# A change to a kernel

A Trainium2 kernel in raw Bass. Each change is traced through the code before it is run; then its result is given, and at the end why.

## The inputs

From the reference program:

~~~python
kernel_name = 'mk_prb_d1_jaxref_r4_4aa810'
~~~

The reference program's inputs, by name, type and shape:

~~~text
L0_attn_hidden_states: float32 [4, 1024, 512]
L0_attn_Wq: float32 [512, 2048]
L0_attn_bq: float32 [2048]
L0_attn_Wcmp: float32 [512, 1]
L0_attn_bcmp: float32 [1]
L0_attn_Wk: float32 [512, 128]
L0_attn_bk: float32 [128]
L0_attn_Wv: float32 [512, 128]
L0_attn_bv: float32 [128]
L0_attn_Wlk: float32 [512, 2048]
L0_attn_blk: float32 [2048]
L0_attn_Wlv: float32 [512, 2048]
L0_attn_blv: float32 [2048]
L0_attn_qn_w: float32 [128]
L0_attn_kn_w: float32 [128]
L0_attn_Wo: float32 [2048, 512]
L0_attn_bo: float32 [512]
L0_ffn_input2: float32 [512, 512]
L0_ffn_scale: float32 []
L0_ffn_scale1: float32 []
~~~

## The kernel

This version passes the check below. Parts that the changes do not touch are left out, as marked.

~~~python
from contextlib import ExitStack
import concourse.bass as bass
from concourse import mybir
F32 = mybir.dt.float32
F32R = mybir.dt.float32r
BF16 = mybir.dt.bfloat16
F8 = mybir.dt.float8e4
ALU = mybir.AluOpType
ACT = mybir.ActivationFunctionType
NB, SEQ, HID, NH, D = 4, 1024, 512, 16, 128
NT = SEQ // 128
KT = HID // 128
NG = NH // 2
NU = NB * NG * NT
NTT = NB * NT
NEG = -1e30
GONE = -3e38
BIG = 3.4e38
RMS_EPS = 128 * 1e-6
SQD = float(D) ** 0.5
XR, QR = 4, 2
C_ID, C_MK, C_MG, C_SEL, C_M32, C_N = 0, 128, 512, 640, 672, 704
AHEAD = 9
FIRST_TILES = 7
FIRST, LAST = -AHEAD, NU + 6
SIGNALS = (
    "tr qk v s pt c wo xt bc et kv ct ff "
    "kscale hi_qk p sq el es put_v hi_c wohi hi_x b8 ew put_et css hi_ck c8 "
    "lo_qk rs raw t1 krest add ngr mc m8 ttr mr nm lo_c acc wolo bs ba xv xn wl dg lo_x "
    "eg re wm init nb cke cm crest cadd cks lo_ck bl rsc isc wk tab rs0 "
    "r4 rstd ckp norm t2 sh split bo bo0 ones newck e8 s8 sub sqs qb qd qs qn q8 "
    "d_c d_s d_g d_3 d_t d_kv d_w0 d_w1 d_k0 d_k1 d_ko d_q0 d_q1 d_v0 d_v1 d_h d_b0 d_b1 d_xs d_i0 d_i1 d_is "
    "d_r0 d_r1 d_r2 d_r3 d_r4 d_r5 d_r6 d_r7 "
    "d_a0 d_a1 d_a2 d_a3 d_a4 d_a5 d_a6 d_a7 d_o0 d_o1 d_o2 d_o3 d_o4 d_o5 d_o6 d_o7"
).split()
def units_of(u):
    return [u] if u % 8 == 0 else [u - 1, u] if u % 2 == 0 else [u, u - 1]
def width(u):
    return 32 * (u % 8 + 1)
def nloc(u):
    return 128 if u % 8 == 0 else 256
def first_key(u):
    return 128 if u % 8 == 0 else 0
def pblocks(u):
    return ([0] if u % 8 == 0 else [0, 1]) + ([2] if u % 8 < 4 else [2, 3])
def unit_at(s, lag):
    return s - lag if 0 <= s - lag < NU else None
def tile_base(t):
    return t - AHEAD if t < 8 else 64 * (t // 8 - 1) + 9 + 7 * (t % 8)
LAGS = {"stats": (0, 0, 0), "power": (0, 0, 0), "norm": (1, 1, 1), "turn": (2, 2, 3), "hi": (2, 2, 3), "lo": (2, 2, 3),
        "max": (2, 2, 3), "ew": (3, 3, 4), "wm": (3, 3, 4), "et": (3, 4, 6), "park": (3, 3, 4)}
BLOCK_LAGS = {"kv": (4, 5, 7), "put": (4, 5, 7), "rope": (5, 5, 7), "turn": (6, 7, 9), "hi": (6, 7, 9), "lo": (6, 7, 9)}
def tile_at(s, stage):
    for t in range(NTT):
        if tile_base(t) + LAGS[stage][min(t // 4, 2)] == s:
            return t
    return None
def block_at(s, stage):
    for k in range(NTT // 4):
        if tile_base(4 * k + 3) + BLOCK_LAGS[stage][min(k, 2)] == s:
            return k
    return None
def ffn_base(t):
    return 10 + 7 * t if t < 8 else tile_base(t) + 5
FFN_ORDER = sorted(range(NTT), key=ffn_base)
def ffn_pos(t):
    return FFN_ORDER.index(t)
def ffn_at(s, lag):
    for t in range(NTT):
        if ffn_base(t) + lag == s:
            return t
    return None
def weight_chunks():
    out = [("w", 0, c, c - AHEAD) for c in range(6)]
    for s in range(64):
        gi, i = s // 8, s % 8
        if i == 4:
            out += [("o", gi, 0, s), ("o", gi, 1, s)]
        if i != 4 and i != 7 and gi + 1 < NG:
            out.append(("w", gi + 1, i if i < 4 else i - 1, s))
    return out
CHUNKS = weight_chunks()
KEPT = 16 * 2 * 6
LANDED = []
for _q, (_kind, _, _c, _) in enumerate(CHUNKS):
    LANDED.append((LANDED[_q - 2] if _q >= 2 else 0) + (2 if _kind == "w" and _c < 4 else 1))
def w_index(gi, c):
    return gi * 6 + c
def o_index(gi, c):
    return gi * 2 + c
def build(nc, x, Wq, bq, Wcmp, bcmp, Wk, bk, Wv, bv, Wlk, blk, Wlv, blv, qnw, knw, Wo, bo,
          W2, sc0, sc1, consts, tabs, ctabs, out):
    ctx = ExitStack()
    def sb(name, shape, dt=F32):
        return ctx.enter_context(nc.sbuf_tensor(name, shape, dt))
    def ps(name, shape):
        return ctx.enter_context(nc.psum_tensor(name, shape, F32))
    with ctx:
        S = {name: ctx.enter_context(nc.semaphore("s_" + name)) for name in SIGNALS}
# ... lines 100 to 121 left out
        P = sb("P", [128, 2, 2, 512])
# ... lines 123 to 132 left out
        xt = sb("xt", [128, XR, 512])
        q8 = sb("q8", [128, QR, 512], BF16)
# ... lines 135 to 139 left out
        w2q = sb("w2q", [128, KT, 512], BF16)
        et = sb("et", [128, KT, 128])
# ... lines 142 to 151 left out
        xs = nc.dram_tensor("xs", (NTT, 2, 128, 512), F32, kind="Internal").ap()
        kept = nc.dram_tensor("kept", (NG, 6, 2, 128, 512), F32, kind="Internal").ap()
        kepto = nc.dram_tensor("kepto", (NG, 2, 2, 128, 512), F32, kind="Internal").ap()
        inis = nc.dram_tensor("inis", (NTT, 128, 512), F32, kind="Internal").ap()
# ... lines 156 to 158 left out
        wm = sb("wm", [128, 32])
# ... lines 160 to 176 left out
        bT = ps("bT", [128, 512])
        bS2 = ctx.enter_context(nc.psum_tensor("bS", [128, 2, 512], F32))
        bS = [bS2[:, 0], bS2[:, 1]]
        bP = [ps("bP0", [128, 512]), ps("bP1", [128, 512])]
        bY = ps("bY", [128, 512])
        ident = cst[:, C_ID:C_ID + 128]
        def flat(ap):
            return ap.rearrange("p a b c -> p (a b c)")
        def pair(ap):
            return ap.rearrange("p a b -> p (a b)")
        def f32(ap):
            return ap.bitcast(F32)
        def rows(t):
            return acc[:, t, :] if t < 8 else ini[:, t % 2, :]
        def rows_loaded(e, t):
            if t < 8:
                e.wait_ge(S["d_a%d" % t], 16)
            else:
                e.wait_ge(S["d_i%d" % (t % 2)], 16 * ((t - 8) // 2 + 3))
        def slot8(t):
            return min(t, NT)
        def bc(ap, n):
            return ap.rearrange("(a n) -> a n", a=1).broadcast_to([128, n])
        def qk_of(w, u):
            p = 2 - u % 2
            return w[:, :, 0:p + 1:p, :]
        def logits_of(t):
            return (bY if t >= FIRST_TILES else bS[1])[:, 0:128]
        def bias_of(u, h):
            n = 2 * (u // 8 % NG) + h
            return blT[:, n:n + 1]
        def mask_of(u):
            a = C_MK + 128 * (u % 8 > 0 and u % 2 == 0)
            return cst[:, a:a + nloc(u)]
        def w_halves(gi, c):
            w = gi % 2
            if c < 4:
                return wh[:, w, c, 0:512], wl[:, w, c, 0:512]
            k0 = 2 * (c - 4)
            return wh[:, w, k0:k0 + 2, 512:768], wl[:, w, k0:k0 + 2, 512:768]
        def kept_of(g, c, n):
            return kept[g, c, n] if c < 4 else kept[g, c, n].rearrange("p (k n) -> p k n", k=2)
        def weights_there(e, gi, parts):
            if gi < NG:
                e.wait_ge(S["split"], w_index(gi, parts[-1]) + 1)
            else:
                e.wait_ge(S["d_%s%d" % ("q" if parts[0] == 0 else "v", gi % 2)], 32 * len(parts) * (gi // 2 - 3))
        def wo_there(e, gi):
            if gi < NG:
                e.wait_ge(S["wolo"], o_index(gi, 1) + 1)
            else:
                e.wait_ge(S["d_h"], 64 * (gi - NG + 1))
        def run_sync(e):
# ... lines 230 to 251 left out
            def keep(gi, c):
                e.wait_ge(S["split"], w_index(gi, c) + 1)
                for n, half in enumerate(w_halves(gi, c)):
                    e.dma_start(kept_of(gi, c, n), f32(half)).then_inc(S["d_k%d" % (gi % 2)], 16)
            def keep_wo(gi, c):
                e.wait_ge(S["wolo"], o_index(gi, c) + 1)
                e.dma_start(kepto[gi, c, 0], f32(woh[:, c, :])).then_inc(S["d_ko"], 16)
                e.dma_start(kepto[gi, c, 1], f32(wol[:, c, :])).then_inc(S["d_ko"], 16)
            def fetch_w(gi, c):
                if c == 0:
                    e.wait_ge(S["qk"], 8 * (gi - 1))
                    e.wait_ge(S["v"], 8 * (gi - 1))
                    for w in range(2):
                        e.wait_ge(S["d_k%d" % w], KEPT * NG // 2)
                landed = S["d_%s%d" % ("q" if c < 4 else "v", gi % 2)]
                for n, half in enumerate(w_halves(gi, c)):
                    e.dma_start(f32(half), kept_of(gi % NG, c, n)).then_inc(landed, 16)
            def fetch_wo(gi):
                e.wait_ge(S["wo"], 8 * gi)
                e.wait_ge(S["d_ko"], 16 * 4 * NG)
                for c in range(2):
                    e.dma_start(f32(woh[:, c, :]), kepto[gi % NG, c, 0]).then_inc(S["d_h"], 16)
                    e.dma_start(f32(wol[:, c, :]), kepto[gi % NG, c, 1]).then_inc(S["d_h"], 16)
            def load_bias(gi):
                g = gi % NG
                if gi >= 2:
                    e.wait_ge(S["raw"], 8 * (gi - 1))
                for j, w in enumerate((bq, blk)):
                    for h in range(2):
                        o = g * 256 + h * 128
                        src = w[o:o + 128].rearrange("(a d) -> a d", a=1).broadcast_to([128, 128])
                        e.dma_start(br[:, gi % 2, h, j, :], src).then_inc(S["d_b%d" % (gi % 2)], 16)
            def load_acc(t):
                i = t % 8
                if t < 8:
                    e.dma_start(acc[:, i, :], x[0, i * 128:(i + 1) * 128, :]).then_inc(S["d_a%d" % i], 16)
                    return
                e.wait_ge(S["d_is"], 16 * (t - 7))
                e.wait_ge(S["d_o%d" % i], 16 * (t // 8))
                e.dma_start(acc[:, i, :], inis[t]).then_inc(S["d_a%d" % i], 16)
            def load_w2(kt):
                if kt >= 2:
                    e.wait_ge(S["c8"], kt - 1)
                e.dma_start(ini[:, kt % 2, :], W2[kt * 128:(kt + 1) * 128, :]).then_inc(S["d_i%d" % (kt % 2)], 16)
            def load_ini(t):
                if t < 10:
                    e.wait_ge(S["c8"], KT)
                else:
                    e.wait_ge(S["d_is"], 16 * (t - 9))
                e.dma_start(ini[:, t % 2, :], x[t // 8, (t % 8) * 128:(t % 8 + 1) * 128, :]).then_inc(
                    S["d_i%d" % (t % 2)], 16)
            def park_ini(t):
                e.wait_ge(S["init"], ffn_pos(t) + 1)
                e.dma_start(inis[t], ini[:, t % 2, :]).then_inc(S["d_is"], 16)
            def park_x(t):
                e.wait_ge(S["lo_x"], t + 1)
                e.dma_start(xs[t, 0], pair(f32(xsh[:, :, :]))).then_inc(S["d_xs"], 16)
                e.dma_start(xs[t, 1], pair(f32(xsl[:, :, :]))).then_inc(S["d_xs"], 16)
            def fetch_x(t):
                u = t // 8 * 64 - 8 + t % 8
                e.wait_ge(S["qk"], u + 1)
                e.wait_ge(S["v"], u + 1)
                e.wait_ge(S["d_xs"], 32 * (t - 7))
                e.dma_start(pair(f32(xh[:, t % 8])), xs[t, 0]).then_inc(S["d_r%d" % (t % 8)], 16)
                e.dma_start(pair(f32(xl[:, t % 8])), xs[t, 1]).then_inc(S["d_r%d" % (t % 8)], 16)
            def store(u):
                b, i = u // 64, u % 8
                if b == 0:
                    e.wait_ge(S["bo0"], i + 1)
                else:
                    e.wait_ge(S["acc"], u + 1)
                e.dma_start(out[b, i * 128:(i + 1) * 128, :], acc[:, i, :]).then_inc(S["d_o%d" % i], 16)
# ... lines 324 to 350 left out
            e.dma_start(blT[:, :], blv.rearrange("(h d) -> d h", d=128),
                        allow_slow_non_contiguous=True).then_inc(S["d_3"], 16)
            qnext = 6
            for s in range(FIRST, LAST):
# ... lines 355 to 358 left out
                if tile_at(s, "park") is not None and tile_at(s, "park") >= 8:
                    park_x(tile_at(s, "park"))
                if u6 is not None and (u6 // 8) % 8 == 7 and s < NU:
                    store(u6)
                if u8 is not None and (u8 // 8) % 8 == 7 and u8 + 8 < NU:
                    load_acc(u8 // 64 * 8 + 8 + u8 % 8)
                if u2 is not None and (u2 // 8) % 8 == 7 and u2 + 8 < NU:
                    fetch_x(u2 // 64 * 8 + 8 + u2 % 8)
                while qnext < len(CHUNKS) and CHUNKS[qnext][3] <= s + 1:
                    load_chunk(qnext)
                    qnext += 1
                for kind, gi, c, split_at in CHUNKS:
                    if kind == "w" and max(split_at, 0) + 2 == s:
                        keep(gi, c)
                    if kind == "o" and split_at + 1 == s:
                        keep_wo(gi, c)
                if s >= 56 and s % 8 < 6 and s // 8 + 1 < NU // 8:
                    fetch_w(s // 8 + 1, s % 8)
                if s % 8 == 6 and 0 < s // 8 + 1 < NU // 8:
                    load_bias(s // 8 + 1)
                if 2 <= s < 2 + KT:
                    load_w2(s - 2)
                t = ffn_at(s, 5)
                if t is not None and t >= 8:
                    park_ini(t)
                t = tile_at(s + 1, "stats")
                if t is not None and t >= 8:
                    load_ini(t)
            for u in range(NU - 7, NU):
                store(u)
            for i in range(NT):
                e.wait_ge(S["d_o%d" % i], 16 * NB)
        def run_tensor(e):
            free = {"T": None, "Y": None, "V": None}
            def x_there(u):
                if u < 8:
                    e.wait_ge(S["lo_x"], u + 1)
                elif u // 8 % NG == 0:
                    e.wait_ge(S["d_r%d" % (u % 8)], 32 * (u // 64))
            def proj_qk(u, half):
                gi, i, w = u // 8, u % 8, u // 8 % 2
# ... lines 400 to 411 left out
                if half == 1:
                    last.then_inc(S["qk"], 1)
            def proj_v(u):
                gi, i, w = u // 8, u % 8, u // 8 % 2
                if free["V"]:
                    e.wait_ge(S["lo_c"], free["V"])
                if i == 0:
                    weights_there(e, gi, (4, 5))
                x_there(u)
                for kt in range(KT):
# ... lines 422 to 425 left out
                    last = e.matmul(bVC[:, 0:256], al, b, start=False, stop=kt == KT - 1)
                last.then_inc(S["v"], 1)
            def tr(u):
                e.wait_ge(S["kscale"], u + 1)
                if free["T"]:
                    e.wait_ge(S[free["T"][0]], free["T"][1])
                for k in range(4):
                    last = e.transpose(bT[:, k * 128:(k + 1) * 128], raw[:, u % 2, k // 2, k % 2, :], ident)
                last.then_inc(S["tr"], 1)
                free["T"] = ("lo_qk", u + 1)
            def scores(u, h):
                b, i, C = u // 64, u % 8, width(u)
                if h == 0:
                    e.wait_ge(S["lo_qk"], u + 1)
                    if u == 0:
                        e.wait_ge(S["eg"], FIRST_TILES)
                    if b == 0 and i % 4 == 0:
                        e.wait_ge(S["lo_ck"], i // 4 + 1)
                    if i % 4 == 0 and b:
                        e.wait_ge(S["newck"], 2 * b - 1 + i // 4)
                if u >= 1:
                    e.wait_ge(S["es"], 2 * (u - 1) + h + 1)
                a, b_ = first_key(u), 256 + C
                q_, ql_ = qkh[:, h, 0, :], qkl[:, h, 0, :]
                kh = qkh[:, h, 1:5, :].rearrange("p a c -> p (a c)")[:, a:b_]
                kl = qkl[:, h, 1:5, :].rearrange("p a c -> p (a c)")[:, a:b_]
                e.matmul(bS[h][:, a:b_], q_, kh, start=True, stop=False)
                e.matmul(bS[h][:, a:b_], q_, kl, start=False, stop=False)
                e.matmul(bS[h][:, a:b_], ql_, kh, start=False, stop=True).then_inc(S["s"], 1)
            def turn_p(u, h):
                a = 2 * u + h
                e.wait_ge(S["norm"], a + 1)
                if a >= 2:
                    e.wait_ge(S["p"], a - 1)
                for n, k in enumerate(pblocks(u)):
                    last = e.transpose(bP[h][:, n * 128:(n + 1) * 128], P[:, u % 2, h, k * 128:(k + 1) * 128], ident)
                last.then_inc(S["pt"], 1)
            def values(u, h):
                b, i = u // 64, u % 8
                ts_ = units_of(u)
                if h == 0:
                    e.wait_ge(S["p"], 2 * u + 2)
                    e.wait_ge(S["put_v"], min(u + 3, NU))
                    if u + 3 >= NU:
                        e.wait_ge(S["lo_c"], u)
                    if i % 4 == 0:
                        e.wait_ge(S["css"], 2 * b + i // 4 + 1)
                    for n in range(i // 4 + 1):
                        c = slice((len(ts_) + n) * 128, (len(ts_) + n + 1) * 128)
                        e.matmul(bVC[:, 256:512], cv[:, b % 2, n, :], pt[:, :, c], start=n == 0, stop=False)
                dst = bVC[:, 256 + h * 128:384 + h * 128]
                for n, t in enumerate(ts_):
                    last = e.matmul(dst, v_[:, t % 4, h, :], pt[:, h, n * 128:(n + 1) * 128],
                                    start=False, stop=n == len(ts_) - 1 and h == 1)
                last.then_inc(S["c"], 1)
                free["V"] = u + 1
            def out_proj(u, h):
                if h == 0:
                    e.wait_ge(S["lo_c"], u + 1)
                    e.wait_ge(S[free["Y"][0]], free["Y"][1])
                    if u % 8 == 0:
                        wo_there(e, u // 8)
# ... lines 488 to 491 left out
                if h == 1:
                    last.then_inc(S["wo"], 1)
                    free["Y"] = ("acc", u + 1)
            def turn_x(t):
                e.wait_ge(S["xn"], t + 1)
                if free["T"]:
                    e.wait_ge(S[free["T"][0]], free["T"][1])
                for kt in range(KT):
                    last = e.transpose(bT[:, kt * 128:(kt + 1) * 128], xt[:, t % XR, kt * 128:(kt + 1) * 128], ident)
                last.then_inc(S["xt"], 1)
                free["T"] = ("lo_x", t + 1)
            def logits(t):
                e.wait_ge(S["dg"], t + 1)
                if t >= FIRST_TILES:
                    e.wait_ge(S[free["Y"][0]], free["Y"][1])
                    free["Y"] = ("eg", t + 1)
                elif t:
                    e.wait_ge(S["eg"], t)
                e.matmul(logits_of(t), minus1[:, :], dg[:, :], start=True, stop=True).then_inc(S["bc"], 1)
            def entries(t):
                e.wait_ge(S["wm"], t + 1)
                if free["Y"]:
                    e.wait_ge(S[free["Y"][0]], free["Y"][1])
                for kt in range(KT):
                    last = e.matmul(bY[:, kt * 32:(kt + 1) * 32], xt[:, t % XR, kt * 128:(kt + 1) * 128], wm[:, :],
                                    start=True, stop=True)
                last.then_inc(S["et"], 1)
                free["Y"] = ("put_et", t + 1)
            def ckv(k):
                e.wait_ge(S["put_et"], 4 * k + 4)
                e.wait_ge(S[free["Y"][0]], free["Y"][1])
                if k == 0:
                    e.wait_ge(S["d_kv"], 16 * 4)
                    e.wait_ge(S["nb"], 1)
                for kt in range(KT):
                    e.matmul(bY[:, 0:256], et[:, kt, :], wkv[:, kt, :], start=kt == 0, stop=False)
                e.matmul(bY[:, 0:256], minus1[0:1, :], bkv[:, :], start=False, stop=True).then_inc(S["kv"], 1)
                free["Y"] = ("css", k + 1)
            def turn_ck(k):
                e.wait_ge(S["cks"], k + 1)
                e.wait_ge(S[free["T"][0]], free["T"][1])
                e.transpose(bT[:, 0:128], ckr[:, 0:128], ident).then_inc(S["ct"], 1)
                free["T"] = ("lo_ck", k + 1)
            def ffn(t):
                e.wait_ge(S["q8"], 4 + ffn_pos(t) + 1)
                e.wait_ge(S[free["Y"][0]], free["Y"][1])
                for kt in range(KT):
                    last = e.matmul(bY[:, :], q8[:, ffn_pos(t) % QR, kt * 128:(kt + 1) * 128], w2q[:, kt, :],
                                    start=kt == 0, stop=kt == KT - 1)
                last.then_inc(S["ff"], 1)
                free["Y"] = ("init", ffn_pos(t) + 1)
            e.wait_ge(S["d_c"], 16)
            for s in range(FIRST, 0):
                if tile_at(s, "turn") is not None:
                    turn_x(tile_at(s, "turn"))
                    logits(tile_at(s, "turn"))
                if tile_at(s, "et") is not None:
                    entries(tile_at(s, "et"))
                if block_at(s, "kv") is not None:
                    ckv(block_at(s, "kv"))
            for s in range(LAST):
                u0, u1, u2, u3, u4, u5 = (unit_at(s, lag) for lag in range(6))
                if u0 is not None:
                    proj_qk(u0, 0)
                if block_at(s, "turn") is not None:
                    turn_ck(block_at(s, "turn"))
                if tile_at(s, "turn") is not None:
                    turn_x(tile_at(s, "turn"))
                if u2 is not None:
                    scores(u2, 0)
                    scores(u2, 1)
                if block_at(s, "kv") is not None:
                    ckv(block_at(s, "kv"))
                if tile_at(s, "et") is not None:
                    entries(tile_at(s, "et"))
                if ffn_at(s, 3) is not None:
                    ffn(ffn_at(s, 3))
                if u4 is not None:
                    values(u4, 0)
                    values(u4, 1)
                if tile_at(s, "turn") is not None:
                    logits(tile_at(s, "turn"))
                if u0 is not None:
                    proj_qk(u0, 1)
                if u1 is not None:
                    tr(u1)
                if u5 is not None:
                    out_proj(u5, 0)
                    out_proj(u5, 1)
                if u3 is not None:
                    turn_p(u3, 0)
                    turn_p(u3, 1)
                if u1 is not None:
                    proj_v(u1)
        def run_scalar(e):
            def hi_qk(u):
                e.wait_ge(S["tr"], u + 1)
                if u >= 1:
                    e.wait_ge(S["s"], 2 * (u - 1) + 2)
                e.activation(qk_of(qkh, u), bT[:, :].rearrange("p (h k c) -> p h k c", h=2, k=2),
                             ACT.Copy).then_inc(S["hi_qk"], 1)
            def put_p(u, h):
                n = len(pblocks(u)) * 128
                e.wait_ge(S["pt"], 2 * u + h + 1)
                if u >= 1:
                    e.wait_ge(S["c"], 2 * (u - 1) + h + 1)
                e.activation(pt[:, h, 0:n], bP[h][:, 0:n], ACT.Copy).then_inc(S["p"], 1)
            def squares(u):
                e.wait_ge(S["raw"], u + 1)
                if u >= 1:
                    e.wait_ge(S["sqs"], u)
                e.activation(sq[:, :, 0:128], raw[:, u % 2].rearrange("p a b c -> p (a b) c"), ACT.Square).then_inc(S["sq"], 1)
            def kscale(u):
                e.wait_ge(S["r4"], u + 1)
                e.wait_ge(S["add"], u + 1)
                e.wait_ge(S["krest"], u + 1)
                for h in range(2):
                    k_ = raw[:, u % 2, h, 1, :]
                    last = e.activation(k_, k_, ACT.Copy, scale=r4[:, u % 4, 2 * h + 1:2 * h + 2])
                last.then_inc(S["kscale"], 1)
            def exp_l(u, h):
                pl = P[:, u % 2, h, 0:nloc(u)]
                e.wait_ge(S["nm"], u + 1)
                e.activation(pl, pl, ACT.Exp, scale=r4[:, u % 4, 2 * h:2 * h + 1], bias=nm[:, u % 4, h, 1:2],
                             accum_out=su[:, u % 4, h, 1:2]).then_inc(S["el"], 1)
            def exp_8(u, h):
                e.wait_ge(S["nm"], u + 1)
                if u >= 2:
                    e.wait_ge(S["mr"], 2 * (u - 2) + 2)
                    e.wait_ge(S["s8"], u - 1)
                e.activation(e8[:, u % 2, h, :], mm[:, u % 4, h, 0:8], ACT.Exp, scale=r4[:, u % 4, 2 * h:2 * h + 1],
                             bias=nm[:, u % 4, h, 0:1]).then_inc(S["e8"], 1)
            def exp_s(u, h):
                C = width(u)
                e.wait_ge(S["nm"], u + 1)
                if u >= 2:
                    e.wait_ge(S["sub"], u - 1)
                e.activation(es[:, u % 2, h, 0:C], bS[h][:, 256:256 + C], ACT.Exp,
                             scale=r4[:, u % 4, 2 * h:2 * h + 1], bias=nm[:, u % 4, h, 0:1]).then_inc(S["es"], 1)
            def put_v(u):
                e.wait_ge(S["v"], u + 1)
                if u >= 3:
                    e.wait_ge(S["c"], 2 * (u - 3) + 2)
                e.activation(pair(v_[:, u % 4]), bVC[:, 0:256], ACT.Copy).then_inc(S["put_v"], 1)
            def hi_c(u):
                e.wait_ge(S["c"], 2 * u + 2)
                if u >= 2:
                    e.wait_ge(S["wo"], u - 1)
                if u == 0:
                    e.wait_ge(S["bl"], 1)
                for h in range(2):
                    last = e.activation(ch[:, u % 2, h, :], bVC[:, 256 + h * 128:384 + h * 128], ACT.Identity,
                                        bias=bias_of(u, h))
                last.then_inc(S["hi_c"], 1)
            def hi_wo(q):
                gi, c = CHUNKS[q][1:3]
                e.wait_ge(S["d_w%d" % (q % 2)], 16 * LANDED[q])
                if gi >= 1:
                    e.wait_ge(S["wo"], 8 * gi)
                    e.wait_ge(S["d_ko"], 64 * gi)
                e.activation(woh[:, c, :], wr[:, q % 2, :], ACT.Copy).then_inc(S["wohi"], 1)
            def hi_x(t):
                e.wait_ge(S["xt"], t + 1)
                if t >= 9:
                    e.wait_ge(S["d_xs"], 32 * (t - 8))
                dst = xh[:, t] if t < 8 else xsh[:, :, :]
                e.activation(pair(dst), bT[:, :], ACT.Copy).then_inc(S["hi_x"], 1)
            def cast_x(t):
                if t >= 8:
                    e.wait_ge(S["qd"], KT + (ffn_pos(t - 1) + 1 if t > 8 else 0))
                if t == 0:
                    e.wait_ge(S["isc"], 1)
                e.activation(a8[:, slot8(t), :], bT[:, :], ACT.Copy, scale=isc[:, 0:1], saturate=False)
                e.activation(b8[:, slot8(t), :], bT[:, :], ACT.Copy, scale=isc[:, 2:3],
                             saturate=False).then_inc(S["b8"], 1)
            def cast_w2(kt):
                e.wait_ge(S["d_i%d" % (kt % 2)], 16 * (kt // 2 + 1))
                if kt:
                    e.wait_ge(S["qd"], kt)
                e.activation(a8[:, NT, :], ini[:, kt % 2, :], ACT.Copy, scale=isc[:, 1:2], saturate=False)
                e.activation(b8[:, NT, :], ini[:, kt % 2, :], ACT.Copy, scale=isc[:, 3:4], saturate=False).then_inc(S["c8"], 1)
            def diagonal(t):
                e.wait_ge(S["wl"], t + 1)
                if t == 0:
                    e.wait_ge(S["d_c"], 16)
                if t >= 1:
                    e.wait_ge(S["bc"], t)
                e.activation(dg[:, :], ident, ACT.Copy, scale=smt[:, t % 2, 2:3]).then_inc(S["dg"], 1)
            def exp_w(t):
                e.wait_ge(S["eg"], t + 1)
                if t >= 2:
                    e.wait_ge(S["wm"], t - 1)
                e.activation(eg[:, t % 2, :], eg[:, t % 2, :], ACT.Exp, scale=-1.0, bias=smt[:, t % 2, 3:4], accum_out=smt[:, t % 2, 4:5])
                e.activation(smt[:, t % 2, 5:6], smt[:, t % 2, 2:3], ACT.Exp, bias=smt[:, t % 2, 3:4]).then_inc(S["ew"], 1)
            def put_et(t):
                e.wait_ge(S["et"], t + 1)
                if t >= 4:
                    e.wait_ge(S["kv"], t // 4)
                e.activation(et[:, :, (t % 4) * 32:(t % 4 + 1) * 32], bY[:, 0:128].rearrange("p (k c) -> p k c", k=KT),
                             ACT.Copy).then_inc(S["put_et"], 1)
            def put_kv(k):
                b = k // 2
                e.wait_ge(S["kv"], k + 1)
                if k >= 1:
                    e.wait_ge(S["ct"], k)
                    e.wait_ge(S["css"], k)
                e.activation(ckr[:, :], bY[:, 0:128], ACT.Copy)
                if b >= 2:
                    e.wait_ge(S["c"], 2 * (64 * (b - 1) - 1) + 1)
                e.activation(cv[:, b % 2, k % 2, :], bY[:, 128:256], ACT.Copy)
                e.activation(junk[:, :], bY[:, 0:128], ACT.Square, accum_out=sm[:, 12:13]).then_inc(S["css"], 1)
            def hi_ck(k):
                b = k // 2
                e.wait_ge(S["ct"], k + 1)
                if b >= 2:
                    e.wait_ge(S["newck"], 2 * (b - 1))
                c = slice((k % 2) * 128, (k % 2 + 1) * 128)
                if b == 0:
                    dst = qkh[:, :, 3 + k % 2, :]
                    src = bT[:, 0:128].unsqueeze(1).broadcast_to([128, 2, 128])
                else:
                    dst, src = ckh[:, c], bT[:, 0:128]
                e.activation(dst, src, ACT.Copy).then_inc(S["hi_ck"], 1)
# ... lines 715 to 721 left out
                if tile_at(s, "ew") is not None:
                    exp_w(tile_at(s, "ew"))
# ... lines 724 to 728 left out
                if tile_at(s, "et") is not None:
                    put_et(tile_at(s, "et"))
# ... lines 731 to 734 left out
                if tile_at(s, "ew") is not None:
                    exp_w(tile_at(s, "ew"))
# ... lines 737 to 743 left out
                if tile_at(s, "et") is not None:
                    put_et(tile_at(s, "et"))
# ... lines 746 to 773 left out
        def run_vector(e):
            def put_qk(u):
                e.wait_ge(S["qk"], u + 1)
                if u % 8 == 0:
                    e.wait_ge(S["d_b%d" % (u // 8 % 2)], 64 * (u // 16 + 1))
                if u >= 2:
                    e.wait_ge(S["tr"], u - 1)
                e.tensor_tensor(flat(raw[:, u % 2]), bQK[:, :], flat(br[:, u // 8 % 2]), ALU.add).then_inc(S["raw"], 1)
            def rope_a(u):
                e.wait_ge(S["raw"], u + 1)
                if u >= 1:
                    e.wait_ge(S["add"], u)
                else:
                    e.wait_ge(S["tab"], 1)
                e.tensor_tensor(t1[:, :, :, :], raw[:, u % 2, :, :, 0:64],
                                tA[:, :, u % 8, :].unsqueeze(1).broadcast_to([128, 2, 2, 64]), ALU.mult).then_inc(S["t1"], 1)
            def sum_qk(u):
                e.wait_ge(S["sq"], u + 1)
                if u == 0:
                    e.wait_ge(S["ones"], 1)
                if u >= 4:
                    e.wait_ge(S["r4"], u - 3)
                e.tensor_reduce(ss[:, u % 4], sq[:, :, :], mybir.AxisListType.X, ALU.add).then_inc(S["sqs"], 1)
            def rope_add(u):
                e.wait_ge(S["t1"], u + 1)
                e.wait_ge(S["t2"], u + 1)
                e.tensor_tensor(raw[:, u % 2, :, :, 0:64], t1[:, :, :, :], t2[:, :, :, :],
                                ALU.add).then_inc(S["add"], 1)
            def lo_qk(u):
                e.wait_ge(S["hi_qk"], u + 1)
                e.tensor_tensor(qk_of(qkl, u), bT[:, :].rearrange("p (h k c) -> p h k c", h=2, k=2),
                                f32(qk_of(qkh, u)), ALU.subtract).then_inc(S["lo_qk"], 1)
            def neg_r(u):
                e.wait_ge(S["r4"], u + 1)
                e.tensor_scalar(ngr[:, u % 4], r4[:, u % 4, 0:4:2], -1.0, None, ALU.mult,
                                ALU.bypass).then_inc(S["ngr"], 1)
            def mask_cmp(u):
                d_ = bS2[:, :, 256 + width(u) - 32:256 + width(u)]
                e.wait_ge(S["s"], 2 * u + 2)
                e.tensor_tensor(d_, d_, cst[:, C_M32:C_M32 + 32].unsqueeze(1).broadcast_to([128, 2, 32]),
                                ALU.add).then_inc(S["mc"], 1)
            def mask_max(u, h):
                e.wait_ge(S["s"], 2 * u + h + 1)
                if u >= 2:
                    e.wait_ge(S["pt"], 2 * (u - 2) + h + 1)
                e.tensor_tensor_reduce(P[:, u % 2, h, 0:nloc(u)], bS[h][:, first_key(u):256], mask_of(u), 1.0, GONE,
                                       ALU.add, ALU.max, mm[:, u % 4, h, 8:9]).then_inc(S["ttr"], 1)
            def max8(u, h):
                e.wait_ge(S["mc"], u + 1)
                e.max(mm[:, u % 4, h, 0:8], bS[h][:, 256:256 + width(u)]).then_inc(S["m8"], 1)
            def neg_max(u):
                m = mm[:, u % 4, :, 0:9:8]
                e.wait_ge(S["m8"], 2 * u + 2)
                e.wait_ge(S["ttr"], 2 * u + 2)
                if u % 8 == 0:
                    e.wait_ge(S["ngr"], u // 8 + 1)
                    by, first, r = NEG / 10, ALU.max, ngr[:, u % 4]
                else:
                    e.wait_ge(S["r4"], u + 1)
                    by, first, r = -1.0, ALU.mult, r4[:, u % 4, 0:4:2]
                e.scalar_tensor_tensor(out=nm[:, u % 4], in0=m, scalar=by, in1=r.unsqueeze(2).broadcast_to([128, 2, 2]),
                                       op0=first, op1=ALU.mult).then_inc(S["nm"], 1)
            def strike(u, h):
                C, a = width(u), 2 * u + h
                e.wait_ge(S["e8"], a + 1)
                e.wait_ge(S["es"], a + 1)
                if u >= 1:
                    e.wait_ge(S["sub"], u)
                e.match_replace(rp[:, h, 0:C], e8[:, u % 2, h, :], es[:, u % 2, h, 0:C], 0.0).then_inc(S["mr"], 1)
            def sum_8(u):
                e.wait_ge(S["e8"], 2 * u + 2)
                if u >= 4:
                    e.wait_ge(S["rs"], u - 3)
                e.tensor_reduce(su[:, u % 4, :, 0], e8[:, u % 2], mybir.AxisListType.X, ALU.add).then_inc(S["s8"], 1)
            def sums(u):
                e.wait_ge(S["s8"], u + 1)
                e.wait_ge(S["el"], 2 * u + 2)
                e.tensor_scalar(rs[:, u % 4], su[:, u % 4], 1e-9, None, ALU.max, ALU.bypass).then_inc(S["rs0"], 1)
            def inverse(u):
                e.wait_ge(S["s8"], u + 1)
                e.wait_ge(S["el"], 2 * u + 2)
                if u % 8 == 0:
                    e.wait_ge(S["rs0"], u // 8 + 1)
                e.reciprocal(rs[:, u % 4], (su if u % 8 else rs)[:, u % 4]).then_inc(S["rs"], 1)
            def lo_c(u):
                e.wait_ge(S["hi_c"], u + 1)
                for h in range(2):
                    last = e.scalar_tensor_tensor(out=cl[:, u % 2, h, :], in0=bVC[:, 256 + h * 128:384 + h * 128],
                                                  scalar=bias_of(u, h), in1=f32(ch[:, u % 2, h, :]), op0=ALU.add,
                                                  op1=ALU.subtract)
                last.then_inc(S["lo_c"], 1)
            def add_out(u):
                a = acc[:, u % 8, :]
                e.wait_ge(S["wo"], u + 1)
                if (u // 8) % 8 != 0:
                    e.wait_ge(S["acc"], u - 7)
                elif u < 64:
                    e.wait_ge(S["xn"], u + 1)
                else:
                    e.wait_ge(S["bo"], u // 64 * 8 + u % 8 - 7)
                if u < 64 and u + 5 >= ffn_base(u % 8) + 3:
                    e.wait_ge(S["init"], ffn_pos(u % 8) + 1)
                e.tensor_tensor(a, bY[:, :], a, ALU.add).then_inc(S["acc"], 1)
            def lo_wo(q):
                gi, c = CHUNKS[q][1:3]
                e.wait_ge(S["wohi"], o_index(gi, c) + 1)
                e.tensor_tensor(wol[:, c, :], wr[:, q % 2, :], f32(woh[:, c, :]), ALU.subtract).then_inc(S["wolo"], 1)
            def norm_stats(t):
                rows_loaded(e, t)
                if t >= 2:
                    e.wait_ge(S["xn"], t - 1)
                e.bn_stats(st[:, t % 2, 0:6], rows(t)).then_inc(S["bs"], 1)
                e.wait_ge(S["bs"], t + 1)
                e.bn_aggr(st[:, t % 2, 6:8], st[:, t % 2, 0:6]).then_inc(S["ba"], 1)
                e.wait_ge(S["ba"], t + 1)
                e.tensor_scalar(st[:, t % 2, 8:9], st[:, t % 2, 7:8], 1e-5, None, ALU.add, ALU.bypass).then_inc(S["xv"], 1)
            def normalise(t):
                xs = xt[:, t % XR, :]
                e.wait_ge(S["rstd"], t + 1)
                if t >= XR:
                    e.wait_ge(S["et"], t - XR + 1)
                e.tensor_scalar(xs, rows(t), st[:, t % 2, 6:7], st[:, t % 2, 9:10], ALU.subtract, ALU.mult).then_inc(S["xn"], 1)
                e.wait_ge(S["xn"], t + 1)
                if t >= 2:
                    e.wait_ge(S["ew"], t - 1)
                e.tensor_tensor_reduce(junkd[:, :], xs, wcb[:, :], 1.0, bcm[:, 0:1], ALU.mult, ALU.add,
                                       smt[:, t % 2, 2:3]).then_inc(S["wl"], 1)
            def lo_x(t):
                hi, lo = (xh[:, t], xl[:, t]) if t < 8 else (xsh[:, :, :], xsl[:, :, :])
                e.wait_ge(S["b8"], t + 1)
                if t >= 9:
                    e.wait_ge(S["d_xs"], 32 * (t - 8))
                e.tensor_tensor(pair(lo), bT[:, :], f32(pair(hi)), ALU.subtract).then_inc(S["lo_x"], 1)
            def group_max(t):
                e.wait_ge(S["bc"], t + 1)
                if t >= 2:
                    e.wait_ge(S["ew"], t - 1)
                e.tensor_tensor_reduce(eg[:, t % 2, :], logits_of(t), cst[:, C_MG:C_MG + 128], 1.0, -GONE, ALU.add, ALU.min,
                                       smt[:, t % 2, 3:4]).then_inc(S["eg"], 1)
            def excess(n):
                if n < KT:
                    e.wait_ge(S["c8"], n + 1)
                    a, b = a8[:, NT, :], b8[:, NT, :]
                else:
                    t = FFN_ORDER[n - KT]
                    e.wait_ge(S["b8"], t + 1)
                    a, b = a8[:, slot8(t), :], b8[:, slot8(t), :]
                if n:
                    e.wait_ge(S["qs"], n)
                e.tensor_scalar(qa[:, :], a, 240.0, -240.0, ALU.min, ALU.max)
                e.tensor_scalar(qb[:, :], b, 120.0, -120.0, ALU.min, ALU.max).then_inc(S["qb"], 1)
                e.wait_ge(S["qb"], n + 1)
                e.tensor_tensor(qb[:, :], b, qb[:, :], ALU.subtract).then_inc(S["qd"], 1)
            def rejoin(n):
                dst = w2q[:, n, :] if n < KT else q8[:, (n - KT) % QR, :]
                e.wait_ge(S["qd"], n + 1)
                if n >= KT + QR:
                    e.wait_ge(S["ff"], n - KT - QR + 1)
                e.scalar_tensor_tensor(out=dst, in0=qb[:, :], scalar=2.0, in1=qa[:, :], op0=ALU.mult,
                                       op1=ALU.add).then_inc(S["qs"], 1)
            def weights4(t):
                e.wait_ge(S["ew"], t + 1)
                e.reciprocal(smt[:, t % 2, 10:11], smt[:, t % 2, 4:5]).then_inc(S["re"], 1)
                e.wait_ge(S["re"], t + 1)
                if t >= 1:
                    e.wait_ge(S["et"], t)
                e.tensor_scalar(wm[:, :], cst[:, C_SEL:C_SEL + 32], smt[:, t % 2, 10:11], smt[:, t % 2, 5:6], ALU.mult,
                                ALU.mult).then_inc(S["wm"], 1)
            def init(t, s):
                a = rows(t)
                e.wait_ge(S["ff"], ffn_pos(t) + 1)
                e.wait_ge(S["xn"], t + 1)
                if t < 8:
                    done = [u for u in range(t, 64, 8) if u < s - 5]
                    if done:
                        e.wait_ge(S["acc"], done[-1] + 1)
                e.scalar_tensor_tensor(out=a, in0=bY[:, :], scalar=isc[:, 4:5], in1=a, op0=ALU.mult,
                                       op1=ALU.add).then_inc(S["init"], 1)
            def rope_ck(k):
                e.wait_ge(S["css"], k + 1)
# ... lines 954 to 967 left out
            def lo_ck(k):
                e.wait_ge(S["hi_ck"], k + 1)
                if k < 2:
                    lo, hi = qkl[:, :, 3 + k, :], qkh[:, :, 3 + k, :]
                    src = bT[:, 0:128].unsqueeze(1).broadcast_to([128, 2, 128])
                else:
                    c = slice((k % 2) * 128, (k % 2 + 1) * 128)
                    lo, hi, src = ckl[:, c], ckh[:, c], bT[:, 0:128]
                e.tensor_tensor(lo, src, f32(hi), ALU.subtract).then_inc(S["lo_ck"], 1)
# ... lines 977 to 992 left out
                if tile_at(s, "wm") is not None:
                    weights4(tile_at(s, "wm"))
# ... lines 995 to 1001 left out
            for s in range(LAST):
# ... lines 1003 to 1035 left out
                    if u2 % 8 == 0:
                        sums(u2)
                    inverse(u2)
                if u5 is not None:
                    add_out(u5)
                if tile_at(s, "stats") is not None:
                    norm_stats(tile_at(s, "stats"))
                if tile_at(s, "norm") is not None:
                    normalise(tile_at(s, "norm"))
                if tile_at(s, "wm") is not None:
                    weights4(tile_at(s, "wm"))
                if block_at(s, "rope") is not None:
                    rope_ck(block_at(s, "rope"))
                for q, c in enumerate(CHUNKS):
                    if c[0] == "o" and c[3] == s:
                        lo_wo(q)
                if u0 is not None and u0 % 8 == 0:
                    neg_r(u0)
                if ffn_at(s, 0) is not None:
                    excess(KT + ffn_pos(ffn_at(s, 0)))
                if ffn_at(s, 1) is not None:
                    rejoin(KT + ffn_pos(ffn_at(s, 1)))
                if 5 <= s < 5 + KT:
                    excess(s - 5)
                    rejoin(s - 5)
                if s == 0:
                    e.wait_ge(S["d_3"], 32)
                    e.tensor_scalar(blT[:, :], blT[:, :], 0.5, None, ALU.mult, ALU.bypass).then_inc(S["bl"], 1)
        def run_gpsimd(e):
            def power_qk(u):
                e.wait_ge(S["sqs"], u + 1)
                if u >= 4:
                    e.wait_ge(S["es"], 2 * (u - 4) + 2)
                    e.wait_ge(S["e8"], 2 * (u - 4) + 2)
                    e.wait_ge(S["el"], 2 * (u - 4) + 2)
                e.tensor_tensor(r4[:, u % 4], ss[:, u % 4], mh[:, 0:4], ALU.pow).then_inc(S["r4"], 1)
            def power_x(t):
                e.wait_ge(S["xv"], t + 1)
                e.tensor_tensor(st[:, t % 2, 9:10], st[:, t % 2, 8:9], mh[:, 0:1], ALU.pow).then_inc(S["rstd"], 1)
            def power_ck(k):
                e.wait_ge(S["cke"], k + 1)
                e.tensor_tensor(sm[:, 14:15], sm[:, 13:14], mh[:, 0:1], ALU.pow).then_inc(S["ckp"], 1)
            def rope_rest(u):
                kr = raw[:, u % 2, :, 1, 64:128]
                e.wait_ge(S["sq"], u + 1)
                e.tensor_tensor(kr, kr, wqk[:, :].unsqueeze(1).broadcast_to([128, 2, 64]),
                                ALU.mult).then_inc(S["krest"], 1)
            def keep_8(u):
                C = width(u)
                e.wait_ge(S["mr"], 2 * u + 2)
                if u >= 2:
                    e.wait_ge(S["pt"], 2 * (u - 2) + 2)
                e.tensor_tensor(P[:, u % 2, :, 256:256 + C], es[:, u % 2, :, 0:C], rp[:, :, 0:C],
                                ALU.subtract).then_inc(S["sub"], 1)
            def normalise_p(u, h):
                C, top_ = width(u), 128 * (u % 8 // 4 + 1)
                if h == 0 and C < top_:
                    if u >= 2:
                        e.wait_ge(S["pt"], 2 * (u - 2) + 2)
                    e.memset(P[:, u % 2, :, 256 + C:256 + top_], 0.0)
                pl, pc = P[:, u % 2, h, 0:nloc(u)], P[:, u % 2, h, 256:256 + C]
                if h == 0:
                    e.wait_ge(S["rs"], u + 1)
                    e.wait_ge(S["sub"], u + 1)
                e.tensor_scalar(pl, pl, rs[:, u % 4, h, 1:2], 0.5, ALU.mult, ALU.mult)
                e.tensor_scalar(pc, pc, rs[:, u % 4, h, 0:1], 0.5, ALU.mult, ALU.mult).then_inc(S["norm"], 1)
            def rope_b(u):
                e.wait_ge(S["raw"], u + 1)
                if u >= 1:
                    e.wait_ge(S["add"], u)
                else:
                    e.wait_ge(S["tab"], 1)
                for k in range(2):
                    d_, s_ = slice(32 * k, 32 * k + 32), slice(32 - 32 * k, 64 - 32 * k)
                    last = e.tensor_tensor(t2[:, :, :, d_], raw[:, u % 2, :, :, s_],
                                           tB[:, :, u % 8, d_].unsqueeze(1).broadcast_to([128, 2, 2, 32]), ALU.mult)
                last.then_inc(S["t2"], 1)
            def split(q):
                _, gi, c, _ = CHUNKS[q]
                h_, l_ = w_halves(gi, c)
                src = wr[:, q % 2, :] if c < 4 else wr[:, q % 2, :].rearrange("p (k n) -> p k n", k=2)
                e.wait_ge(S["d_w%d" % (q % 2)], 16 * LANDED[q])
                if gi >= 2:
                    e.wait_ge(S["qk"], 8 * (gi - 1))
                    e.wait_ge(S["v"], 8 * (gi - 1))
                    e.wait_ge(S["d_k%d" % (gi % 2)], KEPT * (gi // 2))
                e.tensor_scalar(h_, src, 1.0, 1.0, ALU.mult, ALU.mult).then_inc(S["sh"], 1)
                e.wait_ge(S["sh"], w_index(gi, c) + 1)
                e.tensor_tensor(l_, src, f32(h_), ALU.subtract).then_inc(S["split"], 1)
            def add_bo(t):
                a = acc[:, t % 8, :]
                if t < 8:
                    e.wait_ge(S["acc"], 56 + t + 1)
                    e.wait_ge(S["d_3"], 32)
                else:
                    e.wait_ge(S["d_a%d" % (t % 8)], 16 * (t // 8 + 1))
                e.tensor_tensor(a, a, bob[:, :], ALU.add).then_inc(S["bo0" if t < 8 else "bo"], 1)
            def quant_nan(n):
                dst = w2q[:, n, :] if n < KT else q8[:, (n - KT) % QR, :]
                e.wait_ge(S["qs"], n + 1)
                if n:
                    e.wait_ge(S["q8"], n)
                e.tensor_scalar(qn[:, :], dst, BIG / 450.0, 0.0, ALU.mult, ALU.mult).then_inc(S["qn"], 1)
                e.wait_ge(S["qn"], n + 1)
                e.tensor_tensor(dst, dst, qn[:, :], ALU.add).then_inc(S["q8"], 1)
            def new_ck(b, n):
                e.wait_ge(S["lo_ck"], 2 * b + n + 1)
                e.wait_ge(S["s"], 2 * (64 * b - 1) + 2)
                for dst, src in ((qkh, ckh), (qkl, ckl)):
                    s_ = f32(src[:, n * 128:(n + 1) * 128]).unsqueeze(1).broadcast_to([128, 2, 128])
                    last = e.tensor_copy(dst[:, :, 3 + n, :], s_)
                last.then_inc(S["newck"], 1)
            def tables():
                b8_ = [128, NT, 64]
# ... lines 1150 to 1210 left out
        def _(e):
            run_sync(e)
        @block.tensor
        def _(e):
            run_tensor(e)
        @block.scalar
        def _(e):
            run_scalar(e)
        @block.vector
        def _(e):
            run_vector(e)
        @block.gpsimd
        def _(e):
            run_gpsimd(e)
# ... lines 1225 to 1237 left out
    def table(pos):
        ang = pos.astype(f)[:, None] * inv[None, :].astype(f)
        co, si = np.cos(ang).astype(f), np.sin(ang).astype(f)
        both = np.stack([np.concatenate([co, co], 1), np.concatenate([-si, si], 1)])
        return np.ascontiguousarray(both.reshape(2, -1, 128, 64).transpose(0, 2, 1, 3))
    return c, table(np.arange(SEQ)), table(np.arange(1, SEQ // 4 + 1) * 4 - 1)
_INS = ["hidden_states", "Wq", "bq", "Wcmp", "bcmp", "Wk", "bk", "Wv", "bv", "Wlk", "blk", "Wlv", "blv",
        "qn_w", "kn_w", "Wo", "bo"]
def kernel(**inputs):
# ... lines 1247 to 1255 left out
    for name, v in given.items():
# ... lines 1257 to 1259 left out
        args.append(nc.dram_tensor("in_" + name, a.shape, mybir.dt.from_np(a.dtype), kind="ExternalInput").ap())
    out = nc.dram_tensor("out_0", (NB, SEQ, HID), F32, kind="ExternalOutput").ap()
# ... lines 1262 to 1265 left out
~~~

## The check

Each version is built for the chip and then run in the instruction-level simulator with its race detector on. The run must end, and the outputs must be finite and agree with the reference within bounds. A version can fail by a data race, a semaphore race, a deadlock, NaN or inf, wrong values, a read of memory that it has not written, or a refusal by the build. The simulator fills memory that was never written with NaN and refuses most reads of bytes that still belong to an earlier tile. The race detector takes semaphore waits and drains, with what follows from them, as order. Queue order serves between TensorE's matmuls and transposes, except in the row-tile case below; on another engine it does not order a compute instruction's write after an earlier compute instruction's read, whatever the distance. It also counts as data races, when nothing orders them, two engines on one PSUM bank and 32-partition quadrant, reads included; two matmuls from different row tiles of one tiling mode into one bank and quadrant; and two Pool instructions in which different Q7 cores both read or both write the same 16 partitions, the cores being counted from each operand's start partition. A wait on an engine's compute instruction covers its earlier compute instructions. Most reads of SBUF or PSUM bytes last written under another tensor's name are refused, padding included.

## Change 1, to the kernel above

~~~diff
--- before.py
+++ after.py
@@ -48,7 +48,7 @@
 def tile_base(t):
     return t - AHEAD if t < 8 else 64 * (t // 8 - 1) + 9 + 7 * (t % 8)
 LAGS = {"stats": (0, 0, 0), "power": (0, 0, 0), "norm": (1, 1, 1), "turn": (2, 2, 3), "hi": (2, 2, 3), "lo": (2, 2, 3),
-        "max": (2, 2, 3), "ew": (3, 3, 4), "wm": (3, 3, 4), "et": (3, 4, 6), "park": (3, 3, 4)}
+        "max": (2, 2, 3), "ew": (3, 3, 4), "wm": (3, 3, 4), "et": (3, 4, 5), "park": (3, 3, 4)}
 BLOCK_LAGS = {"kv": (4, 5, 7), "put": (4, 5, 7), "rope": (5, 5, 7), "turn": (6, 7, 9), "hi": (6, 7, 9), "lo": (6, 7, 9)}
 def tile_at(s, stage):
     for t in range(NTT):
@@ -61,7 +61,7 @@
             return k
     return None
 def ffn_base(t):
-    return 10 + 7 * t if t < 8 else tile_base(t) + 5
+    return 10 + 7 * t if t < 8 else tile_base(t) + 9
 FFN_ORDER = sorted(range(NTT), key=ffn_base)
 def ffn_pos(t):
     return FFN_ORDER.index(t)
@@ -202,6 +202,8 @@
             return w[:, :, 0:p + 1:p, :]
         def logits_of(t):
             return (bY if t >= FIRST_TILES else bS[1])[:, 0:128]
+        def entries_of(t):
+            return (bY if t < 8 else bT)[:, 0:128]
         def bias_of(u, h):
             n = 2 * (u // 8 % NG) + h
             return blT[:, n:n + 1]
@@ -378,7 +380,7 @@
                     load_bias(s // 8 + 1)
                 if 2 <= s < 2 + KT:
                     load_w2(s - 2)
-                t = ffn_at(s, 5)
+                t = ffn_at(s, 4)
                 if t is not None and t >= 8:
                     park_ini(t)
                 t = tile_at(s + 1, "stats")
@@ -510,13 +512,28 @@
                 e.matmul(logits_of(t), minus1[:, :], dg[:, :], start=True, stop=True).then_inc(S["bc"], 1)
             def entries(t):
                 e.wait_ge(S["wm"], t + 1)
-                if free["Y"]:
-                    e.wait_ge(S[free["Y"][0]], free["Y"][1])
+                bank = "Y" if t < 8 else "T"
+                if free[bank]:
+                    e.wait_ge(S[free[bank][0]], free[bank][1])
                 for kt in range(KT):
-                    last = e.matmul(bY[:, kt * 32:(kt + 1) * 32], xt[:, t % XR, kt * 128:(kt + 1) * 128], wm[:, :],
+                    last = e.matmul(entries_of(t)[:, kt * 32:(kt + 1) * 32], xt[:, t % XR, kt * 128:(kt + 1) * 128], wm[:, :],
                                     start=True, stop=True)
                 last.then_inc(S["et"], 1)
-                free["Y"] = ("put_et", t + 1)
+                free[bank] = ("put_et", t + 1)
+            def entries_ffn(t, f):
+                e.wait_ge(S["wm"], t + 1)
+                e.wait_ge(S[free["T"][0]], free["T"][1])
+                e.wait_ge(S["q8"], 4 + ffn_pos(f) + 1)
+                e.wait_ge(S[free["Y"][0]], free["Y"][1])
+                for kt in range(KT):
+                    c = slice(kt * 128, (kt + 1) * 128)
+                    m = e.matmul(entries_of(t)[:, kt * 32:(kt + 1) * 32], xt[:, t % XR, c], wm[:, :], start=True, stop=True)
+                    if kt == KT - 1:
+                        m.then_inc(S["et"], 1)
+                    last = e.matmul(bY[:, :], q8[:, ffn_pos(f) % QR, c], w2q[:, kt, :], start=kt == 0, stop=kt == KT - 1)
+                last.then_inc(S["ff"], 1)
+                free["T"] = ("put_et", t + 1)
+                free["Y"] = ("init", ffn_pos(f) + 1)
             def ckv(k):
                 e.wait_ge(S["put_et"], 4 * k + 4)
                 e.wait_ge(S[free["Y"][0]], free["Y"][1])
@@ -562,9 +579,11 @@
                     scores(u2, 1)
                 if block_at(s, "kv") is not None:
                     ckv(block_at(s, "kv"))
-                if tile_at(s, "et") is not None:
+                if tile_at(s, "et") is not None and ffn_at(s, 3) is not None:
+                    entries_ffn(tile_at(s, "et"), ffn_at(s, 3))
+                elif tile_at(s, "et") is not None:
                     entries(tile_at(s, "et"))
-                if ffn_at(s, 3) is not None:
+                elif ffn_at(s, 3) is not None:
                     ffn(ffn_at(s, 3))
                 if u4 is not None:
                     values(u4, 0)
@@ -687,7 +706,7 @@
                 e.wait_ge(S["et"], t + 1)
                 if t >= 4:
                     e.wait_ge(S["kv"], t // 4)
-                e.activation(et[:, :, (t % 4) * 32:(t % 4 + 1) * 32], bY[:, 0:128].rearrange("p (k c) -> p k c", k=KT),
+                e.activation(et[:, :, (t % 4) * 32:(t % 4 + 1) * 32], entries_of(t).rearrange("p (k c) -> p k c", k=KT),
                              ACT.Copy).then_inc(S["put_et"], 1)
             def put_kv(k):
                 b = k // 2
~~~

### Trace

1. The hunks in order.
 - `LAGS["et"]` third entry goes from 6 to 5, which moves `entries` and `put_et` for tiles t >= 8.
 - `ffn_base` for t >= 8 goes from `tile_base(t) + 5` to `+ 9`. It drives `FFN_ORDER`, `ffn_pos` and the slots of `excess`, `rejoin`, `ffn`, `init` and `park_ini`, and the indices of q8, `ff`, `qs`, `qd` and `init`.
 - New `entries_of(t)`: bank bY for t < 8, bT for the rest.
 - `park_ini` goes from lag 5 to lag 4 (`d_is`, `ini`, `inis`).
 - `entries` picks `free["Y"]` or `free["T"]`. New `entries_ffn` interleaves four matmuls into bT with four into bY (`et`, `ff`).
 - The tensor loop becomes if/elif/elif.
 - `put_et` reads `entries_of(t)`.

2. Slots. `tile_base(8..15)` = 9, 16, 23, 30, 37, 44, 51, 58, and `tile_base(16)` = 73. `et` for tile 8 was at s = 15 and is now at 14, then 21, ..., 63, and 78 for tile 16. The new `ffn_base` for tiles 8..15 is 18, 25, ..., 60, 67; tile 16 has 82. Tiles 0..7 keep 10, 17, ..., 59. At lag 3, tile 8 has `ffn` at 21, the `et` slot of tile 9, so the pairing is real. Tile 15 has 70 with no `et`, which the last `elif` serves. Tiles 0..7 have `ffn` at 13, 20, ..., 62, never on an `et` slot. No stage is dropped by the elif.

3. Does the bank move order its users? For tile 8 at s = 14, `entries` waits `S[free["T"]]`, which is `lo_qk` of the last `tr`, and sets `("put_et", 9)`. The later `tr` waits that. `lo_qk` itself waits `hi_qk`, so both readers of bT are finished. In `entries_ffn` the `et` increment sits on the last bT matmul; the following bY matmul is another bank. Each bT matmul has start and stop on disjoint 32 columns, and the bY group keeps its own bank, so neither clears the other's written bits. All matmuls of `entries` and `entries_ffn` use 128 rows, so no row tiles differ among them. Operands are the same kinds as before. The scalar loop order is left out in part and is not guessed.

4. Is `wm` ready with `et` at lag 5? `weights4` for tile 8 runs at 9 + 4 = 13, `entries` at 14. `weights4(9)` at 20 waits `et` >= 9, given at 14. That closes.

5. New FFN order: tile 0 (10), 1 (17), 8 (18), 2 (24), 9 (25), 3 (31), 10 (32), and so on. Thus `ffn_pos(1)` = 1 and `ffn_pos(8)` = 2. Earlier it was 0 (10), 8 (14), 1 (17), 9 (21), with at least three slots between neighbours. Now tile 1 and tile 8 are one slot apart. Does the one-slot gap survive the vector queue?

6. The printed vector loop has `if ffn_at(s, 0) is not None: excess(KT + ffn_pos(ffn_at(s, 0)))` and after it `if ffn_at(s, 1) is not None: rejoin(KT + ffn_pos(ffn_at(s, 1)))`. `excess(n)` has `if n: e.wait_ge(S["qs"], n)`, and only `rejoin(n)` increments `qs`, by 1. KT = 512 // 128 = 4. The counts are:
 - s = 5..8: `excess(s - 5)` then `rejoin(s - 5)`, so `qs` reaches 4.
 - s = 10: `excess(4)` waits `qs` >= 4 and is met. s = 11: `rejoin(4)`, `qs` = 5.
 - s = 17: `excess(5)` for tile 1 waits 5 and is met.
 - s = 18: `ffn_at(18, 0)` is tile 8, so `excess(6)` waits `qs` >= 6. `ffn_at(18, 1)` is tile 1, so `rejoin(5)`, the sixth increment, is issued after it on the same queue.
 The vector engine waits for an increment that its own later instruction would give. The Trainium skill (PSUM page) calls the VectorE queue strict FIFO, so `rejoin(5)` cannot overtake. Nothing else increments `qs`. In the old schedule tile 8 had `rejoin` at 15 and `excess` of tile 1 came at 17, so it was met.

7. Could `ffn_at(18, 0)` return another tile? It returns the first t with `ffn_base(t) + 0 == 18`; 10 + 7t never equals 18, and tile 8 gives 9 + 9 = 18. The wait in `excess` comes after `b8` >= 9, which is given around s = 12 and is not the obstacle. The finding stands.

8. Sync side. Where t and t + 2 are tiles of one batch, `park_ini(t)` at `tile_base(t) + 13` and `load_ini(t + 2)` share a slot, park first: tile 8 at s = 22, tile 10 loaded at s = 22 with `d_is` >= 16. That closes. `load_acc(15)` waits `d_is` >= 128, eight parks. If `u8` is `unit_at(s, 8)`, as its name says though its line is left out, it stands at s = 71, before `park_ini(15)` at 67 + 4 = 71 in the same body. Only seven parks, 112, would be there: a second hang, later than the first.

9. Other rings. `rejoin(6)` would wait `ff` >= 1, given at s = 13. `cast_x(9)` at s = 19 waits `qd` >= 7, from `excess(6)` at 18, which never runs. Scalar and tensor then pile up behind the vector engine.

10. Weighing. The `qs` wait at s = 18 is certain on every schedule and rests wholly on printed lines. The `load_acc(15)` cycle is second and partly on an unseen line. No race was found before s = 18 in the printed bank move, and a wait that is never met gives no values to compare. The forecast is a hang: the vector engine stops at `excess(6)` and the other engines stop behind it.

Verdict before the run: it deadlocks (chance of passing: 3 in 100).

### Result

The version deadlocked.

~~~text
DeadlockException: Deadlock detected!
simulate(): machine quiescent with 19 timeline(s) still parked — deadlock:
  Core 0: DVE waits for an instruction of its own.
  Core 0: DVE is stuck at I-32290 (TensorScalarPtr, kernel.py:942): s_qs (Sem185) is 5 and must be >= 
~~~

## Trying a fix

Step 6 holds: the cut message's `s_qs` at 5 is `excess(6)` at s = 18, ahead of `rejoin(5)`; line 942 fits its first `tensor_scalar`. `rejoin` must go first. Step 8 likely holds too, so `park_ini(15)` must precede `load_acc(15)`.

~~~diff
--- before.py
+++ after.py
@@ -363,4 +363,7 @@
                 if u6 is not None and (u6 // 8) % 8 == 7 and s < NU:
                     store(u6)
+                t = ffn_at(s, 4)
+                if t is not None and t >= 8:
+                    park_ini(t)
                 if u8 is not None and (u8 // 8) % 8 == 7 and u8 + 8 < NU:
                     load_acc(u8 // 64 * 8 + 8 + u8 % 8)
@@ -381,7 +384,4 @@
                 if 2 <= s < 2 + KT:
                     load_w2(s - 2)
-                t = ffn_at(s, 4)
-                if t is not None and t >= 8:
-                    park_ini(t)
                 t = tile_at(s + 1, "stats")
                 if t is not None and t >= 8:
@@ -1071,8 +1071,8 @@
                 if u0 is not None and u0 % 8 == 0:
                     neg_r(u0)
+                if ffn_at(s, 1) is not None:
+                    rejoin(KT + ffn_pos(ffn_at(s, 1)))
                 if ffn_at(s, 0) is not None:
                     excess(KT + ffn_pos(ffn_at(s, 0)))
-                if ffn_at(s, 1) is not None:
-                    rejoin(KT + ffn_pos(ffn_at(s, 1)))
                 if 5 <= s < 5 + KT:
                     excess(s - 5)
~~~

At s = 18 `rejoin(5)` now raises `qs` to 6 before `excess(6)` waits for it, and every later one-slot gap closes alike. At s = 71 the eighth park is issued after the wait for 112 in `load_acc(14)` and before the wait for 128, so `d_is` adds up without a stray increment. The risk is the left-out scalar and Pool order around the first `entries_ffn` at s = 21, which no run has reached. A pass is likely. Chance of passing: 83 in 100.

The patched version passed the check.

The run confirms the swap in the simulator; the patched version was not run on a chip. The swap cures the fault, keeping the `qs` wait and the change's interleaving. The `park_ini` move was not tested alone and is likely unneeded: "after the wait for 112 in `load_acc(14)`" guesses a `u8` lag of 8. At the likely lag of 9, `load_acc(14)` shares slot 71 and follows `park_ini(15)`.

## Why change 1 failed

An in-order engine cannot wait for an increment that its own later instruction gives. Both lines stand in one loop body, and the Trainium skill's PSUM page gives VectorE a strict FIFO queue. Before the change the same order was protected by bases at least three slots apart (10, 14, 17, 21). The swap keeps the wait that protects `qa` and `qb`. A chip would hang as well (not run).

The trace in hindsight. The first verdict, a deadlock, was right, and step 6 decided it.

Step 8's "a second hang, later than the first" rested on a left-out line and on the name `u8`, and it is likely false. The printed stores point to another lag. With `s < NU` in the loop and the tail `range(NU - 7, NU)`, a `u6` lag of 6 would store unit NU - 7 twice, while a lag of 7 stores each unit once. A `u8` lag of 9 is then likely. That puts `load_acc(15)` in slot 72, after `park_ini(15)` in 71, even without the moved lines. The try took step 8 over; the pass of the patched version cannot tell, since it carries both changes.

The pass also settles the doubts of step 3 about the bank move, in the simulator. The slot of `cast_x(9)` in step 9 rested on left-out scalar lines.

To carry over. When a change moves pipeline slots so that neighbouring items come one slot apart, check on each in-order engine whether a stage that waits for the previous item's later stage is issued before that stage in the same loop body.
